# A change to a kernel

A Trainium2 kernel in raw Bass. Each change is traced through the code before it is run; then its result is given, and at the end why.

## The kernel

This version passes the check below. Parts that the changes do not touch are left out, as marked.

~~~python
import concourse.bass as bass
# ... lines 2 to 8 stand in the diff
    x_t: bass.AP,
    w_pack: bass.AP,
    a_nat: bass.AP,
    b_nat: bass.AP,
    b1: bass.AP,
    ids: bass.AP,
    kinds_g: bass.AP,
    out: bass.AP,
    sizes,
):
    fp32 = mybir.dt.float32
    bf16 = mybir.dt.bfloat16
    f32r = mybir.dt.float32r
    i32 = mybir.dt.int32
    ALU = mybir.AluOpType
    ACT = mybir.ActivationFunctionType
    B, S, D, L, R, A = sizes
    P = 128
    NS = S // P
    ND = D // P
# ... lines 29 to 35 stand in the diff
    K = TH + 2
    F0 = 64
    M = 128
    DZ = D + 2
    NEG = -1e30
    BIG = 1e38
    LOG2E = 1.4426950408889634
    ROUND = 12582912.0
    LN2_HI = 0.693359375
    LN2_LO = -2.12194440e-4
# ... lines 46 to 52 stand in the diff
    ONE_TWO = struct.unpack("<f", struct.pack("<I", 0x3F803F80))[0]
    NUDGE_TWO = struct.unpack("<f", struct.pack("<I", 0x38B538B5))[0]
    ctx = ExitStack()
    with ctx:
        def sb(name, shape, dt=fp32):
            return ctx.enter_context(nc.sbuf_tensor(name, shape, dt))
        def sem(name):
            return ctx.enter_context(nc.semaphore(name))
        x1 = sb("x1", [P, B, NS, DZ])
        xT = sb("xT", [P, RING, ND, S])
# ... lines 63 to 78 stand in the diff
        ident = sb("ident", [P, P])
        identb = sb("identb", [P, P], bf16)
        ones = sb("ones", [P, P])
        spare = sb("spare", [P, 1])
        own = sb("own", [L * R, L])
        fold = sb("fold", [L * R, L, A])
        biasL = sb("biasL", [L + 1, M])
        hot = sb("hot", [L + 1, 2, B])
        bias = sb("bias", [P, B])
        ids_i = sb("ids_i", [L, 2, B], i32)
        ids_f = sb("ids_f", [L, 2, B])
        part = sb("part", [P, 1])
        low = sb("low", [F0, 1])
        sign = sb("sign", [F0, 1])
        tab = sb("tab", [L, S])
        tab_j = sb("tab_j", [L, S])
        tab_a = sb("tab_a", [L, 1])
        tab_b = sb("tab_b", [L, 1])
        forbidden = sb("forbidden", [G, NT])
        rounds = sb("rounds", [G, 2])
        cnt = sb("cnt", [P, B, NS])
        kindr_i = sb("kindr_i", [G, NG], i32)
        kindr = sb("kindr", [G, NG])
# ... lines 102 to 115 stand in the diff
        rz = sb("rz", [P, 2, NS])
        lB = w_in[:, 0:ND * L * R].rearrange("p (c k) -> p c k", c=ND)
        at = ND * L * R
        w1 = w_in[:, at:at + ND * A].rearrange("p (c a) -> p c a", c=ND)
        at += ND * A
        lAT = w_in[:, at:at + L * ND * R].rearrange("p (l c r) -> p l c r", l=L, c=ND)
        at += L * ND * R
        embT = w_in[:, at:at + ND * L].rearrange("p (c l) -> p c l", c=ND)
        at += ND * L
        v2 = w_in[:, at:at + 1]
        psum = ctx.enter_context(nc.psum_tensor("psum", [P, 8, 512], fp32))
        bank = [psum[:, i, :] for i in range(8)]
        proj_ps = [bank[2], bank[3], bank[0]]
        lora_ps = [bank[4], bank[5], bank[1]]
        score_ps = [bank[6], bank[7]]
        turn_ps = bank[6]
        arg_ps = [bank[0], bank[1]]
# ... lines 133 to 135 left out
        b_loaded = sem("b_loaded")
# ... lines 137 to 158 left out
        hB_ready = sem("hB_ready")
        rB_ready = sem("rB_ready")
        wallB_ready = sem("wallB_ready")
        tT_ones = sem("tT_ones")
        link_d = sem("link_d")
        w_selected = sem("w_selected")
        projected = sem("projected")
        th_ready = sem("th_ready")
        tanh_ready = sem("tanh_ready")
        t_ready = sem("t_ready")
        lora_done = sem("lora_done")
        scored = sem("scored")
        x1_ready = sem("x1_ready")
        carried = sem("carried")
        x1_pool = sem("x1_pool")
        row = sem("row")
        n_link = sem("n_link")
# ... lines 176 to 188 stand in the diff
        yl_ready = sem("yl_ready")
        pooled = sem("pooled")
        z_ready = sem("z_ready")
        r_ready = sem("r_ready")
# ... lines 193 to 202 stand in the diff
            else:
                eng.wait_ge(x1_ready, b - pool_adds(b) + 1)
        def wait_x1(eng, b):
            if on_pool(b):
                eng.wait_ge(x1_pool, pool_adds(b) + 1)
            else:
                eng.wait_ge(x1_ready, b - pool_adds(b) + 1)
        @block.sync
        def _(sp):
            def load_xT(b, n):
                if b >= RING:
                    sp.wait_ge(projected, b + n - RING)
                sp.dma_start(xT[:, b % RING:b % RING + n, :, :], x_t[:, b:b + n, :, :]
                             ).then_inc(xT_loaded[b // 2 % (RING // 2)], 16)
            def load_x(b):
                sp.dma_start(x1[:, b:b + 2, :, 0:D].rearrange("p b c d -> p (b c) d"),
                             x_n[:, b:b + 2, :, :].rearrange("p b c d -> p (b c) d")
                             ).then_inc(x_loaded[b // 2], 16)
# ... lines 221 to 231 stand in the diff
            load_xT(2, 2)
            load_x(0)
            for b in range(4, B, 2):
                load_xT(b, 2)
# ... lines 236 to 250 stand in the diff
            for k in range(V):
                sp.wait_ge(stored[k], 16 * (B // V + (k == (B - 1) % V)))
        @block.gpsimd
        def _(pool):
            done = [0]
            def const(ins):
                done[0] += 1
                ins.then_inc(consts, 1)
                pool.wait_ge(consts, done[0])
            const(nc.gpsimd.memset(ones[:], 1.0))
            nc.gpsimd.affine_select(out=ident[:], in_=ones[:], compare_op=ALU.is_equal, fill=0.0, base=0,
                                    pattern=[[-1, P]], channel_multiplier=1).then_inc(ident_ready, 1)
            const(nc.gpsimd.affine_select(out=own[:], in_=ones[0:L * R, 0:L], compare_op=ALU.is_ge, fill=0.0, base=0,
# ... lines 264 to 268 left out
            nc.gpsimd.memset(strip[:], 0.0).then_inc(strip_clear, 1)
# ... lines 270 to 273 left out
            const(nc.gpsimd.memset(low[:], 0.0))
            for k, (of_a, of_b) in enumerate(((1.0, 1.0), (-1.0, float(S)))):
                for dst, value in ((tab_a, of_a), (tab_b, of_b)):
                    ins = nc.gpsimd.affine_select(out=dst[:], in_=dst[:], compare_op=ALU.not_equal, fill=value, base=-k,
                                                  pattern=[[0, 1]], channel_multiplier=1)
                const(ins)
            nc.gpsimd.tensor_scalar(tab[:], tab_j[:], tab_a[:], tab_b[:], ALU.mult, ALU.add).then_inc(tab_ready, 1)
            nc.gpsimd.affine_select(out=low[:], in_=low[:], compare_op=ALU.not_equal, fill=1.0, base=-(K - 1),
                                    pattern=[[0, 1]], channel_multiplier=1)
            const(nc.gpsimd.affine_select(out=sign[:], in_=ones[0:F0, 0:1], compare_op=ALU.is_ge, fill=0.0, base=-R,
                                          pattern=[[0, 1]], channel_multiplier=1))
            const(nc.gpsimd.affine_select(out=sign[:], in_=sign[:], compare_op=ALU.is_ge, fill=0.0, base=2 * R - 1,
                                          pattern=[[0, 1]], channel_multiplier=-1))
            const(nc.gpsimd.tensor_tensor(low[:], low[:], sign[:], ALU.add))
            nc.gpsimd.tensor_scalar(sign[:], low[:], -2.0, 1.0, ALU.mult, ALU.add).then_inc(signs_ready, 1)
            nc.gpsimd.memset(x1[:, 0:B // 2, :, D:DZ], 1.0)
            nc.gpsimd.memset(x1[:, B // 2:B, :, D:DZ], 1.0).then_inc(tails_ready, 1)
            for t, value in ((0, 1.0), (1, 0.0), (2, 2.0)):
                nc.gpsimd.memset(forbidden[:, t:t + 1], value)
            nc.gpsimd.memset(rounds[:, 0:1], ROUND)
            nc.gpsimd.memset(rounds[:, 1:2], -ROUND).then_inc(tails_ready, 1)
            def language(b):
                return pool.value_load(ids_i[0:1, 0, b:b + 1], min_val=0, max_val=L - 1)
            def select(b, lang):
                if b >= V:
                    pool.wait_ge(projected, b - V + 1)
                nc.gpsimd.tensor_copy(wsel[:, b % V, :, :], wall[:, bass.ds(lang, 1), :, :].rearrange("p a c n -> p (a c) n")
# ... lines 301 to 314 stand in the diff
                nc.gpsimd.affine_select(out=mask[:, t, c, :], in_=mask[:, t, c, :], compare_op=compare, fill=NEG,
                                        base=base, pattern=[[step, S]], channel_multiplier=-step).then_inc(mask_ready, 1)
            def add_lora(b):
                k = pool_adds(b)
                pool.wait_ge(carried, k + 1)
                pool.wait_ge(x_loaded[b // 2], 16)
                nc.gpsimd.tensor_tensor(x1[:, b, :, 0:D], carry[:, k % 2, :].rearrange("p (c d) -> p c d", c=NS), x1[:, b, :, 0:D],
                                        ALU.add).then_inc(x1_pool, 1)
            pool.wait_ge(ids_loaded, 16)
            first = language(0)
            pool.wait_ge(wall_ready, 3)
# ... lines 326 to 335 stand in the diff
                if b == 9:
                    nc.gpsimd.affine_select(out=identb[:], in_=ones[:], compare_op=ALU.is_equal, fill=0.0, base=0,
                                            pattern=[[-1, P]], channel_multiplier=1).then_inc(ident_ready, 1)
                if b == 10:
                    nc.gpsimd.memset(mask[:].rearrange("p t c n -> p (t c n)").bitcast(fp32), NUDGE_TWO).then_inc(mask_ready, 1)
                    pool.wait_ge(mask_ready, 1)
                if 11 <= b < 11 + NT * NS:
# ... lines 343 to 352 stand in the diff
        def _(pe):
            def language(b):
                return pe.value_load(ids_i[0:1, 0, b:b + 1], min_val=0, max_val=L - 1)
            def kind_of(b):
                return pe.value_load(ids_i[0:1, 1, b:b + 1], min_val=0, max_val=NT - 1)
            def project(b):
                if b % 2 == 0:
                    pe.wait_ge(xT_loaded[b // 2 % (RING // 2)], 16 * (b // RING + 1))
                pe.wait_ge(w_selected, b + 1)
                if b >= 3:
                    pe.wait_ge(tanh_ready, b - 2)
                    pe.wait_ge(t_ready, b - 2)
                for c in range(ND):
                    last = nc.tensor.matmul(proj_ps[b % 3][:, 0:S], wsel[:, b % V, c, :], xT[:, b % RING, c, :],
                                            start=(c == 0), stop=(c == ND - 1))
                last.then_inc(projected, 1)
            def expand(b, lang):
                pe.wait_ge(t_ready, b + 1)
                if b >= 3:
                    wait_bank(pe, b - 3)
                for s in range(NS):
                    last = nc.tensor.matmul(lora_ps[b % 3][:, s * D:(s + 1) * D], tT[:, b % V, s * P:(s + 1) * P],
                                            wallB[:, bass.ds(lang, 1), :].rearrange("p a n -> p (a n)"), start=True, stop=True)
# ... lines 376 to 395 stand in the diff
                    pe.wait_ge(t_ready, B - 2)
                    pe.wait_ge(tanh_ready, B - 2)
                if b == 1:
                    wait_bank(pe, B - 3)
                if b >= 2:
                    pe.wait_ge(q_ready, b - 1)
                nc.tensor.matmul(arg_ps[b % 2][:, :], identb[:],
# ... lines 403 to 410 stand in the diff
                pe.wait_ge(yl_ready, b + 1)
                if b == 0:
                    pe.wait_ge(tanh_ready, B)
                    pe.wait_ge(t_ready, B)
                if b == 1:
                    wait_bank(pe, B - 1)
                if FREED_BY[b] is not None:
                    pe.wait_ge(o_ready, FREED_BY[b] + 1)
                elif SLOTS[b] == 2:
                    pe.wait_ge(f_ready, 2)
                    pe.wait_ge(g_ready, 2)
                for j in range(NS):
# ... lines 423 to 429 stand in the diff
            pe.wait_ge(w_loaded, 16)
            for c in range(ND):
                last = nc.tensor.matmul(bank[0][0:L * R, 0:A], lB[:, c, :], w1[:, c, :], start=(c == 0), stop=(c == ND - 1))
            last.then_inc(G_done, 1)
            for c in range(ND):
                last = nc.tensor.matmul(bank[1][0:L, 0:A], embT[:, c, :], w1[:, c, :], start=(c == 0), stop=(c == ND - 1))
            last.then_inc(bias_mm, 1)
            pe.wait_ge(a_loaded, 16)
            pe.wait_ge(G_ready, 1)
            for c in range(ND):
                nc.tensor.matmul(bank[2 + c][:, 0:L * A], a_in[:, c * P:(c + 1) * P],
                                 fold[:].rearrange("k l a -> k (l a)"), start=True, stop=True).then_inc(folded, 1)
            pe.wait_ge(bias_in, 2)
# ... lines 443 to 445 left out
            for c in range(NS):
                last = nc.tensor.matmul(bank[1][:, 192 + c * B:192 + (c + 1) * B], tab[0:NT, c * P:(c + 1) * P], hot[0:NT, 1, :],
                                        start=True, stop=True)
            last.then_inc(bias_mm, 1)
            keep_warm(3)
            pe.wait_ge(strip_ready, 2)
            langs, kinds = [], []
            for b in range(B - 1):
                project(b)
                if B - 7 <= b < B - 4:
                    langs.append(language(b + 4))
                elif B - 4 <= b < B - 2:
                    kinds.append(kind_of(b - B + 4))
                if b == 2:
                    pe.wait_ge(wallB_ready, 1)
                    pe.wait_ge(tT_ones, 1)
                if b >= 2:
# ... lines 463 to 469 stand in the diff
            score(B - 3)
            argument(0, kinds[0])
            expand(B - 2, langs[1])
            score(B - 1)
            expand(B - 1, langs[2])
            argument(1, kinds[1])
            for b in range(B):
# ... lines 477 to 488 stand in the diff
            act.dma_start(biasL[L:L + 1, F0:F0 + A], b1).then_inc(b1_loaded, 16)
            act.dma_start(kindr_i[:], kinds_g).then_inc(kinds_loaded, 16)
            act.wait_ge(w_loaded, 16)
            for k in range(REP):
                last = nc.scalar.copy(wall[:, :, :, k * R:(k + 1) * R], lAT)
            last.then_inc(wall_ready, 1)
# ... lines 495 to 504 stand in the diff
                           ).then_inc(bias_ready, 1)
            act.wait_ge(bias_ready, 1)
            act.wait_ge(tT_ones, 1)
            act.wait_ge(tails_ready, 3)
            def high_t(b):
                act.wait_ge(projected, b + 1)
                if b >= V:
                    act.wait_ge(lora_done, b - V + 1)
                nc.scalar.copy(tT[0:TH, b % V, :], proj_ps[b % 3][0:TH, 0:S]).then_inc(th_ready, 1)
            def squash(b):
                if b >= 2 * V:
                    act.wait_ge(scored, b // 2 * 2 - 2 * V + 2)
                h = b % 2
# ... lines 518 to 543 stand in the diff
                if b >= V:
                    act.wait_ge(pooled, b - V + 1)
                nc.scalar.activation(q[:, b % V, :, :].rearrange("p c n -> p (c n)"), arg_ps[b % 2][:], ACT.Exp, scale=LN2
                                     ).then_inc(q_ready, 1)
            def take(b):
                k = pool_adds(b)
                act.wait_ge(lora_done, b + 1)
                if k >= 2:
                    act.wait_ge(x1_pool, k - 1)
                nc.scalar.copy(carry[:, k % 2, :], lora_ps[b % 3][:]).then_inc(carried, 1)
            for b in range(B):
                high_t(b)
# ... lines 556 to 582 stand in the diff
            def link(ins):
                linked[0] += 1
                ins.then_inc(link_d, 1)
                dve.wait_ge(link_d, linked[0])
            nc.vector.memset(biasL[:], 0.0).then_inc(bias_in, 1)
            link(nc.vector.memset(hot[:], 1.0))
            nc.vector.memset(pre[:, :, 0:1], -BIG)
            nc.vector.memset(suf[:, :, S:S + 1], -BIG)
            nc.vector.memset(tT[:].bitcast(fp32), 1.0).then_inc(tT_ones, 1)
            nc.vector.memset(wallB[:].bitcast(fp32), 0.0).then_inc(rB_ready, 1)
            dve.wait_ge(G_done, 1)
            dve.wait_ge(ident_ready, 3)
            nc.vector.tensor_tensor(fold[:], bank[0][0:L * R, 0:A].rearrange("p (l a) -> p l a", l=1).to_broadcast([L * R, L, A]),
                                    own[:].rearrange("p (l a) -> p l a", a=1).to_broadcast([L * R, L, A]), ALU.mult
                                    ).then_inc(G_ready, 1)
            dve.wait_ge(ids_loaded, 16)
            link(nc.vector.tensor_copy(ids_f[:], ids_i[:]))
            nc.vector.tensor_scalar(hot[0:L, :, :], ids_f[:], part[0:L, :], None, ALU.is_equal)
            dve.wait_ge(bias_mm, 1)
            nc.vector.tensor_copy(biasL[0:L, F0:F0 + A], bank[1][0:L, 0:A]).then_inc(bias_in, 1)
            for c in range(ND):
                dve.wait_ge(folded, c + 1)
                if c == 0:
                    dve.wait_ge(tails_ready, 1)
                nc.vector.tensor_tensor(wall[:, :, c, F0:F0 + A], bank[2 + c][:, 0:L * A].rearrange("p (l a) -> p l a", l=L),
# ... lines 608 to 618 stand in the diff
                                        ALU.subtract).then_inc(t_ready, 1)
            def add_lora(b):
                dve.wait_ge(x_loaded[b // 2], 16)
                dve.wait_ge(lora_done, b + 1)
                nc.vector.tensor_tensor(x1[:, b, :, 0:D], lora_ps[b % 3][:].rearrange("p (c d) -> p c d", c=NS),
                                        x1[:, b, :, 0:D], ALU.add).then_inc(x1_ready, 1)
            def caps(n):
                if n == 0:
                    dve.wait_ge(kinds_loaded, 16)
                    dve.wait_ge(tails_ready, 3)
                    link(nc.vector.tensor_copy(kindr[:], kindr_i[:]))
                elif n == 1:
                    link(nc.vector.tensor_tensor(cap[:], kindr[:].rearrange("p (t g) -> p t g", t=1).to_broadcast([G, NT, NG]),
                                                 forbidden[:].rearrange("p (t g) -> p t g", g=1).to_broadcast([G, NT, NG]),
                                                 ALU.is_equal))
# ... lines 634 to 671 stand in the diff
            dve.wait_ge(tT_ones, 1)
            for b in range(B):
# ... lines 674 to 692 stand in the diff
                    dve.wait_ge(stored[b % V], 16 * (b // V))
                for j in range(NS):
                    last = nc.vector.scalar_tensor_tensor(o[:, b % V, j, :], pool_ps[SLOTS[b]][:, j, 0:D], rz[:, b % 2, j:j + 1],
                                                          x1[:, b, j, 0:D], ALU.mult, ALU.add)
                    if j == NS - 1 or b == B - 1:
                        last.then_inc(o_ready, 1)
# ... lines 699 to 708 stand in the diff
                if SLOTS[b] < SLOTS[b + 1]:
                    z_ps = psum[:, 2 + 2 * SLOTS[b]:6 + 2 * SLOTS[b], D]
                    ins = nc.vector.tensor_tensor(zc[:].rearrange("p b c -> p (b c)"), z_ps,
                                                  cnt[:, b:b + 2, :].rearrange("p b c -> p (b c)"), ALU.mult)
                else:
# ... lines 714 to 735 stand in the diff
            for b in range(B - 2, B):
                k += 1
                output(b, k)
_NAMES = ['x', 'itok_B_0_2', 'itok_B_0_3', 'L0_cond_lora_A', 'L0_cond_lora_B', 'L0_cond_lang_embed',
          'L1_cond_W1', 'L1_cond_b1', 'L1_cond_v']
def laid_out(inputs, np):
    x, kind, lang, lA, lB, emb, w1, b1, v = (np.asarray(inputs[n]) for n in _NAMES)
    B, S, D = x.shape
    L, R, _ = lA.shape
    A = w1.shape[1]
    P = 128
    ND = D // P
    arrays = {
        "x_n": x.reshape(B, S // P, P, D).transpose(2, 0, 1, 3),
        "x_t": x.reshape(B, S, ND, P).transpose(3, 0, 2, 1),
        "w_pack": np.concatenate([
            lB.reshape(L, ND, P, R).transpose(2, 1, 0, 3).reshape(P, -1),
            w1.reshape(ND, P, A).transpose(1, 0, 2).reshape(P, -1),
            lA.reshape(L, R, ND, P).transpose(3, 0, 2, 1).reshape(P, -1),
            emb.reshape(L, ND, P).transpose(2, 1, 0).reshape(P, -1),
            np.concatenate([v, v]).reshape(P, 1),
        ], axis=1),
        "a_nat": lA.reshape(L * R, D),
        "b_nat": np.concatenate([lB.transpose(2, 0, 1).reshape(R, L * D)] * 3 + [emb.reshape(1, L * D)] * 2
# ... lines 760 to 766 stand in the diff
    import numpy as _np
    import concourse.bacc as _bacc
    from concourse import mybir as _mybir
    from concourse.bass_utils import run_bass_kernel_spmd as _run
    nc = _bacc.Bacc("TRN2", target_bir_lowering=False, num_devices=1)
    arrays, sizes = laid_out(inputs, _np)
    B, S, D = sizes[:3]
    args = [nc.dram_tensor(f"in_{k}", a.shape, _mybir.dt.from_np(a.dtype), kind="ExternalInput").ap() for k, a in arrays.items()]
    out = nc.dram_tensor("out", (128, B, S // 128, D), _mybir.dt.float32, kind="ExternalOutput").ap()
    lora_prompt_pool_kernel(nc, *args, out, sizes)
    r = _run(nc, [{f"in_{k}": a for k, a in arrays.items()}], core_ids=[0])
    y = _np.asarray(r.results[0]["out"])
    return _np.ascontiguousarray(y.transpose(1, 2, 0, 3).reshape(B, S, D))
~~~

## The check

Each version is built for the chip and then run in the instruction-level simulator with its race detector on. The run must end, and the outputs must be finite and agree with the reference within bounds. A version can fail by a data race, a semaphore race, a deadlock, NaN or inf, wrong values, a read of memory that it has not written, or a refusal by the build. The simulator fills memory that was never written with NaN and refuses most reads of bytes that still belong to an earlier tile. The race detector takes semaphore waits and drains, with what follows from them, as order. Queue order serves between TensorE's matmuls and transposes, except in the row-tile case below; on another engine it does not order a compute instruction's write after an earlier compute instruction's read, whatever the distance. It also counts as data races, when nothing orders them, two engines on one PSUM bank and 32-partition quadrant, reads included; two matmuls from different row tiles of one tiling mode into one bank and quadrant; and two Pool instructions in which different Q7 cores both read or both write the same 16 partitions, the cores being counted from each operand's start partition. A wait on an engine's compute instruction covers its earlier compute instructions. Most reads of SBUF or PSUM bytes last written under another tensor's name are refused, padding included.

## Change 1, to the kernel above

~~~diff
--- before.py
+++ after.py
@@ -2,7 +2,10 @@
 from concourse import mybir
 from contextlib import ExitStack
 import struct
-G = 16
+SIZE = (8, 24)
+FIRST = (0, 8)
+G = max(SIZE)
+MOVED = 8
 def lora_prompt_pool_kernel(
     nc: bass.Bass,
     x_n: bass.AP,
@@ -29,7 +32,9 @@
     NT = 3
     V = 4
     RING = 8
-    NG = B // G
+    NG = len(SIZE)
+    NR = 16
+    VY = 8
     REP = 3
     TL = (REP - 1) * R
     TH = REP * R
@@ -46,7 +51,8 @@
     LN2 = 0.6931471805599453
     NUDGE = 6e-5 / LN2
     R0 = 10
-    LAST_ON_POOL = 24
+    LEAD = 4
+    ON_POOL = [b for b in range(B) if b % 2 == 1 and b < 16 or b == 19]
     SLOTS = [b % 2 if b < R0 else (b - R0) % 3 for b in range(B)]
     FREED_BY = [max([a for a in range(b) if SLOTS[a] == SLOTS[b]], default=None) for b in range(B)]
     MINUS_TWO = struct.unpack("<f", struct.pack("<I", 0xBF80BF80))[0]
@@ -63,16 +69,16 @@
         tanh = sb("tanh", [2 * A, V, S])
         tT = sb("tT", [P, V, S], f32r)
         q = sb("q", [P, V, NS, S], f32r)
-        yh = sb("yh", [P, V, NS, DZ], f32r)
-        yl = sb("yl", [P, V, NS, DZ], f32r)
+        yh = sb("yh", [P, VY, NS, DZ], f32r)
+        yl = sb("yl", [P, VY, NS, DZ], f32r)
         o = sb("o", [P, V, NS, D])
         w_in = sb("w_in", [P, ND * L * R + ND * A + L * ND * R + ND * L + 1])
         a_in = sb("a_in", [L * R, D])
-        b_in = sb("b_in", [K, L * D])
+        b_in = o[0:K, 2:4, :, :].rearrange("p v c d -> p (v c d)")
         wall = sb("wall", [P, L, ND, M])
         wsel = sb("wsel", [P, V, ND, M])
         hB = sb("hB", [K, L * D], f32r)
-        rB = sb("rB", [K, L * D])
+        rB = o[0:K, 0:2, :, :].rearrange("p v c d -> p (v c d)")
         wallB = sb("wallB", [P, L, D], f32r)
         strip = sb("strip", [P, G - 2 + P])
         mask = sb("mask", [P, NT, NS, S], bf16)
@@ -102,14 +108,16 @@
         cap = sb("cap", [G, NT, NG])
         n_row = sb("n_row", [G, NG, S])
         f_row = sb("f_row", [G, NG, S])
+        s_row = sb("s_row", [G, S])
+        l_row = sb("l_row", [G, S])
         g_row = sb("g_row", [G, NG, S])
         pre = sb("pre", [G, NG, S + 1])
         suf = sb("suf", [G, NG, S + 1])
         m_row = sb("m_row", [G, NG, 2, S])
         n_part = sb("n_part", [G, NG, 2, S], bf16)
         m_part = sb("m_part", [G, NG, 2, S], bf16)
-        n_arg = sb("n_arg", [P, G, S], bf16)
-        m_arg = sb("m_arg", [P, G, S], bf16)
+        n_arg = sb("n_arg", [P, NR, S], bf16)
+        m_arg = sb("m_arg", [P, NR, S], bf16)
         g_col = sb("g_col", [P, NG, NS, G])
         zc = sb("zc", [P, 2, NS])
         carry = sb("carry", [P, 2, NS * D])
@@ -176,13 +184,15 @@
         n_whole = sem("n_whole")
         m_whole = sem("m_whole")
         parts_link = sem("parts_link")
+        s_copied = sem("s_copied")
+        rest_link = sem("rest_link")
         f_ready = sem("f_ready")
         g_row_ready = sem("g_row_ready")
         g_turned = sem("g_turned")
         g_ready = sem("g_ready")
         n_ready = sem("n_ready")
         m_ready = sem("m_ready")
-        moved = [sem(f"moved{k}") for k in range(3)]
+        moved = [sem(f"moved{k}") for k in range(B // MOVED)]
         arg_ready = sem("arg_ready")
         q_ready = sem("q_ready")
         yh_ready = sem("yh_ready")
@@ -193,10 +203,14 @@
         o_ready = sem("o_ready")
         stored = [sem(f"stored{k}") for k in range(V)]
         block = ctx.enter_context(nc.Block())
+        def group(b):
+            return 1 if b >= FIRST[1] else 0
+        def local(b):
+            return b - FIRST[group(b)]
         def on_pool(b):
-            return b % 2 == 1 and b < LAST_ON_POOL
+            return b in ON_POOL
         def pool_adds(b):
-            return min(b, LAST_ON_POOL) // 2
+            return len([a for a in ON_POOL if a < b])
         def wait_bank(eng, b):
             if on_pool(b):
                 eng.wait_ge(carried, pool_adds(b) + 1)
@@ -221,11 +235,12 @@
             def store(b):
                 sp.wait_ge(o_ready, b + 1)
                 sp.dma_start(out[:, b, :, :], o[:, b % V, :, :]).then_inc(stored[b % V], 16)
-            def move(ready, part_of, g, dst, p0, first, rows, arrived):
+            def move(ready, part_of, b, dst, p0):
+                g = group(b)
                 sp.wait_ge(ready, g + 1)
                 for k in range(2):
-                    sp.dma_start(dst[p0 + k:p0 + k + 1, first:first + rows, :], part_of[first:first + rows, g, k, :]
-                                 ).then_inc(moved[arrived], 16)
+                    sp.dma_start(dst[p0 + k:p0 + k + 1, b % NR:b % NR + MOVED, :],
+                                 part_of[local(b):local(b) + MOVED, g, k, :]).then_inc(moved[b // MOVED], 16)
             sp.dma_start(w_in[:], w_pack).then_inc(w_loaded, 16)
             sp.dma_start(ids_i[:], ids).then_inc(ids_loaded, 16)
             load_xT(0, 2)
@@ -236,15 +251,18 @@
                 load_x(b - 2)
             load_x(B - 2)
             sp.wait_ge(arg_clear, 7)
-            move(n_ready, n_part, 0, n_arg, 0, 0, G, 0)
-            move(m_ready, m_part, 0, m_arg, 2, 0, G, 0)
+            move(n_ready, n_part, 0, n_arg, 0)
+            move(m_ready, m_part, 0, m_arg, 2)
             for b in range(B - 1):
                 store(b)
-                if b == G // 2 - 1 or b == G - 1:
-                    first = 0 if b < G // 2 else G // 2
-                    sp.wait_ge(arg_ready, first + G // 2)
-                    move(n_ready, n_part, 1, n_arg, 0, first, G // 2, 1 + 2 * first // G)
-                    move(m_ready, m_part, 1, m_arg, 2, first, G // 2, 1 + 2 * first // G)
+                if b == 0:
+                    move(n_ready, n_part, MOVED, n_arg, 0)
+                if b == 2:
+                    move(m_ready, m_part, MOVED, m_arg, 2)
+                if b in (MOVED - 1, 2 * MOVED - 1):
+                    sp.wait_ge(arg_ready, b + 1)
+                    move(n_ready, n_part, b + 1 + MOVED, n_arg, 0)
+                    move(m_ready, m_part, b + 1 + MOVED, m_arg, 2)
             for j in range(NS):
                 sp.wait_ge(o_ready, B + j)
                 sp.dma_start(out[:, B - 1, j, :], o[:, (B - 1) % V, j, :]).then_inc(stored[(B - 1) % V], 16)
@@ -301,14 +319,25 @@
                                       ).then_inc(w_selected, 1)
             def n_parts(g):
                 pool.wait_ge(n_whole, g + 1)
-                nc.gpsimd.tensor_copy(n_part[:, g, 0, :], n_row[:, g, :]).then_inc(parts_link, 1)
+                of = slice(0, SIZE[g])
+                nc.gpsimd.tensor_copy(n_part[of, g, 0, :], n_row[of, g, :]).then_inc(parts_link, 1)
                 pool.wait_ge(parts_link, 2 * g + 1)
-                nc.gpsimd.tensor_tensor(n_part[:, g, 1, :], n_row[:, g, :], n_part[:, g, 0, :], ALU.subtract).then_inc(n_ready, 1)
+                nc.gpsimd.tensor_tensor(n_part[of, g, 1, :], n_row[of, g, :], n_part[of, g, 0, :], ALU.subtract).then_inc(n_ready, 1)
+            def rest(g):
+                pool.wait_ge(s_copied, 1)
+                of = slice(0, SIZE[g])
+                nc.gpsimd.tensor_scalar(f_row[of, g, :], n_row[of, g, :], -LN2_HI, None, ALU.mult).then_inc(rest_link, 1)
+                pool.wait_ge(rest_link, 1)
+                nc.gpsimd.tensor_tensor(f_row[of, g, :], f_row[of, g, :], s_row[of, :], ALU.add).then_inc(rest_link, 1)
+                nc.gpsimd.tensor_scalar(l_row[of, :], n_row[of, g, :], -LN2_LO, None, ALU.mult).then_inc(rest_link, 1)
+                pool.wait_ge(rest_link, 3)
+                nc.gpsimd.tensor_tensor(f_row[of, g, :], f_row[of, g, :], l_row[of, :], ALU.add).then_inc(f_ready, 1)
             def m_parts(g):
                 pool.wait_ge(m_whole, g + 1)
-                nc.gpsimd.tensor_copy(m_part[:, g, 0, :], m_row[:, g, 1, :]).then_inc(parts_link, 1)
+                of = slice(0, SIZE[g])
+                nc.gpsimd.tensor_copy(m_part[of, g, 0, :], m_row[of, g, 1, :]).then_inc(parts_link, 1)
                 pool.wait_ge(parts_link, 2 * g + 2)
-                nc.gpsimd.tensor_tensor(m_part[:, g, 1, :], m_row[:, g, 1, :], m_part[:, g, 0, :], ALU.subtract).then_inc(m_ready, 1)
+                nc.gpsimd.tensor_tensor(m_part[of, g, 1, :], m_row[of, g, 1, :], m_part[of, g, 0, :], ALU.subtract).then_inc(m_ready, 1)
             def mask_part(n):
                 c, t = n // NT, n % NT
                 compare, base, step = ((ALU.is_ge, -c * P, 1), (ALU.is_ge, c * P, -1), (ALU.not_equal, c * P, -1))[t]
@@ -326,10 +355,10 @@
             for b in range(B):
                 select(b, first if b == 0 else language(b))
                 if 2 <= b < 6:
-                    part_of = slice((b - 2) * (G // 4), (b - 1) * (G // 4))
+                    part_of = slice((b - 2) * (NR // 4), (b - 1) * (NR // 4))
                     nc.gpsimd.memset(n_arg[:, part_of, :].rearrange("p g n -> p (g n)").bitcast(fp32), MINUS_TWO).then_inc(arg_clear, 1)
                 if 6 <= b < 9:
-                    part_of = ((0, 5), (5, 10), (10, G))[b - 6]
+                    part_of = ((0, 5), (5, 10), (10, NR))[b - 6]
                     pool.wait_ge(arg_zero, 1)
                     nc.gpsimd.memset(m_arg[0:2, part_of[0]:part_of[1], :].rearrange("p g n -> p (g n)").bitcast(fp32), ONE_TWO
                                      ).then_inc(arg_clear, 1)
@@ -343,10 +372,11 @@
                     mask_part(b - 11)
                 if b >= 8 and on_pool(b - 7):
                     add_lora(b - 7)
-                if b == G + 7:
+                if b == 18:
                     n_parts(0)
-                if b == G + 14:
+                if b == 20:
                     m_parts(0)
+            rest(1)
             n_parts(1)
             m_parts(1)
         @block.tensor
@@ -376,20 +406,21 @@
                 last.then_inc(lora_done, 1)
             def score(b):
                 pe.wait_ge(tanh_ready, b + 1)
-                k = b // 2 % (G // 2)
-                nc.tensor.matmul(score_ps[b // G][:, 0:S], strip[:, G - 2 - 2 * k:G - 2 - 2 * k + P], tanh[:, b // 2 % V, :],
-                                 start=(k == 0), stop=(k == G // 2 - 1)).then_inc(scored, 2)
+                g, k = group(b), local(b) // 2
+                nc.tensor.matmul(score_ps[g][:, 0:S], strip[:, G - 2 - 2 * k:G - 2 - 2 * k + P], tanh[:, b // 2 % V, :],
+                                 start=(k == 0), stop=(k == SIZE[g] // 2 - 1)).then_inc(scored, 2)
             def keep_warm(n):
                 for _ in range(n):
                     nc.tensor.matmul(bank[7][:, 0:P], ones[:], ones[:], start=True, stop=True)
             def turn_g(g):
                 pe.wait_ge(g_row_ready, g + 1)
+                n = SIZE[g]
                 for s in range(NS):
-                    last = nc.tensor.transpose(turn_ps[:, s * G:(s + 1) * G], g_row[:, g, s * P:(s + 1) * P], ident[0:G, 0:G])
+                    last = nc.tensor.transpose(turn_ps[:, s * n:(s + 1) * n], g_row[0:n, g, s * P:(s + 1) * P], ident[0:n, 0:n])
                 last.then_inc(g_turned, 1)
             def argument(b, kind):
-                if b in (0, G, G + G // 2):
-                    pe.wait_ge(moved[(0, G, G + G // 2).index(b)], 64)
+                if b % MOVED == 0:
+                    pe.wait_ge(moved[b // MOVED], 64)
                 if b == 0:
                     pe.wait_ge(mask_ready, 1 + NT * NS)
                     pe.wait_ge(ident_ready, 4)
@@ -403,8 +434,8 @@
                                  mask[:, bass.ds(kind, 1), :, :].rearrange("p a c n -> p (a c n)"),
                                  start=True, stop=False)
                 for s in range(NS):
-                    last = nc.tensor.matmul(arg_ps[b % 2][:, s * S:(s + 1) * S], n_arg[:, b % G, s * P:(s + 1) * P],
-                                            m_arg[:, b % G, :], start=False, stop=(s == NS - 1))
+                    last = nc.tensor.matmul(arg_ps[b % 2][:, s * S:(s + 1) * S], n_arg[:, b % NR, s * P:(s + 1) * P],
+                                            m_arg[:, b % NR, :], start=False, stop=(s == NS - 1))
                 last.then_inc(arg_ready, 1)
             def pool_rows(b):
                 pe.wait_ge(q_ready, b + 1)
@@ -423,7 +454,7 @@
                     for s in range(NS):
                         for k, part_y in enumerate((yh, yl)):
                             last = nc.tensor.matmul(pool_ps[SLOTS[b]][:, j, 0:DZ], q[:, b % V, s, j * P:(j + 1) * P],
-                                                    part_y[:, b % V, s, :], start=(s + k == 0), stop=(s + k == NS))
+                                                    part_y[:, b % VY, s, :], start=(s + k == 0), stop=(s + k == NS))
                 last.then_inc(pooled, 1)
             pe.wait_ge(consts, 1)
             keep_warm(5)
@@ -463,7 +494,7 @@
                     expand(b - 2, language(b - 2))
                 if b >= 3 and b % 2 == 1:
                     score(b - 2)
-                if b == G + 7:
+                if b == 15:
                     turn_g(0)
             project(B - 1)
             expand(B - 3, langs[0])
@@ -477,12 +508,12 @@
                 pool_rows(b)
                 if b + 2 < B:
                     argument(b + 2, kind_of(b + 2))
-                if b == 4:
+                if b == 2:
                     turn_g(1)
         @block.scalar
         def _(act):
             act.dma_start(a_in[:], a_nat).then_inc(a_loaded, 16)
-            act.dma_start(b_in[:], b_nat).then_inc(b_loaded, 16)
+            act.dma_start(b_in, b_nat).then_inc(b_loaded, 16)
             act.wait_ge(consts, 1)
             nc.scalar.activation(spare[:], ones[:, 0:1], ACT.Tanh)
             act.wait_ge(bias_in, 1)
@@ -495,10 +526,10 @@
             act.wait_ge(strip_clear, 1)
             for h in range(2):
                 nc.scalar.copy(strip[h * A:(h + 1) * A, G - 2 + h:G - 1 + h], v2[h * A:(h + 1) * A, :]).then_inc(strip_ready, 1)
-            nc.scalar.activation(m_arg[:].rearrange("p g n -> p (g n)").bitcast(fp32), ones[:, 0:1].to_broadcast([P, G * S // 2]),
+            nc.scalar.activation(m_arg[:].rearrange("p g n -> p (g n)").bitcast(fp32), ones[:, 0:1].to_broadcast([P, NR * S // 2]),
                                  ACT.Copy, scale=0.0).then_inc(arg_zero, 1)
             act.wait_ge(b_loaded, 16)
-            nc.scalar.copy(hB[:], b_in[:]).then_inc(hB_ready, 1)
+            nc.scalar.copy(hB[:], b_in).then_inc(hB_ready, 1)
             act.wait_ge(bias_mm, 2)
             nc.scalar.copy(bias[:], bank[1][:, 128:128 + B]).then_inc(bias_ready, 1)
             nc.scalar.copy(cnt[:].rearrange("p b c -> p c b"), bank[1][:, 192:192 + NS * B].rearrange("p (c b) -> p c b", c=NS)
@@ -518,26 +549,30 @@
                 nc.scalar.activation(tanh[h * A:(h + 1) * A, b // 2 % V, :], proj_ps[b % 3][F0:F0 + A, 0:S], ACT.Tanh,
                                      bias=bias[F0:F0 + A, b:b + 1]).then_inc(tanh_ready, 1)
             def whole(g):
-                act.wait_ge(scored, (g + 1) * G)
-                nc.scalar.activation(n_row[:, g, :], score_ps[g][0:G, 0:S], ACT.Identity, bias=rounds[:, 0:1], scale=LOG2E
+                act.wait_ge(scored, FIRST[g] + SIZE[g])
+                of = slice(0, SIZE[g])
+                nc.scalar.activation(n_row[of, g, :], score_ps[g][of, 0:S], ACT.Identity, bias=rounds[of, 0:1], scale=LOG2E
                                      ).then_inc(n_link, 1)
                 act.wait_ge(n_link, g + 1)
-                nc.scalar.activation(n_row[:, g, :], n_row[:, g, :], ACT.Identity, bias=rounds[:, 1:2]).then_inc(n_whole, 1)
+                nc.scalar.activation(n_row[of, g, :], n_row[of, g, :], ACT.Identity, bias=rounds[of, 1:2]).then_inc(n_whole, 1)
+                if g == 1:
+                    nc.scalar.copy(s_row[of, :], score_ps[g][of, 0:S]).then_inc(s_copied, 1)
             def grow(g):
                 act.wait_ge(f_ready, g + 1)
-                nc.scalar.activation(g_row[:, g, :], f_row[:, g, :], ACT.Exp).then_inc(g_row_ready, 1)
+                nc.scalar.activation(g_row[0:SIZE[g], g, :], f_row[0:SIZE[g], g, :], ACT.Exp).then_inc(g_row_ready, 1)
             def column(g):
                 act.wait_ge(g_turned, g + 1)
-                nc.scalar.copy(g_col[:, g, :, :].rearrange("p c b -> p (c b)"), turn_ps[:, 0:NS * G]).then_inc(g_ready, 1)
+                n = SIZE[g]
+                nc.scalar.copy(g_col[:, g, :, 0:n], turn_ps[:, 0:NS * n].rearrange("p (c b) -> p c b", c=NS)).then_inc(g_ready, 1)
             def high_y(b):
-                if b % G == 0:
-                    act.wait_ge(g_ready, b // G + 1)
+                if b in FIRST:
+                    act.wait_ge(g_ready, group(b) + 1)
                 wait_x1(act, b)
-                if b >= V:
-                    act.wait_ge(pooled, b - V + 1)
+                if b >= VY:
+                    act.wait_ge(pooled, b - VY + 1)
                 for s in range(NS):
-                    last = nc.scalar.activation(yh[:, b % V, s, :], x1[:, b, s, :], ACT.Copy,
-                                                scale=g_col[:, b // G, s, b % G:b % G + 1])
+                    last = nc.scalar.activation(yh[:, b % VY, s, :], x1[:, b, s, :], ACT.Copy,
+                                                scale=g_col[:, group(b), s, local(b):local(b) + 1])
                 last.then_inc(yh_ready, 1)
             def powers(b):
                 act.wait_ge(arg_ready, b + 1)
@@ -556,27 +591,26 @@
                 squash(b)
                 if b >= 3 and on_pool(b - 3):
                     take(b - 3)
-                if b == G + 2:
+                if b == 10:
                     whole(0)
-                if b == G + 6:
+                if b == 14:
                     grow(0)
-                if b == G + 8:
+                if b == 16:
                     column(0)
-                if b >= G + 9 and b % 2 == 1 and b < B - 1:
-                    high_y((b - G - 9) // 2)
+                if b >= 17 and b % 2 == 1:
+                    high_y((b - 17) // 2)
             powers(0)
             powers(1)
-            high_y(3)
             whole(1)
             for b in range(B):
                 if b + 2 < B:
                     powers(b + 2)
-                if b + 4 < B:
-                    high_y(b + 4)
-                if b == 3:
+                if b == 1:
                     grow(1)
-                if b == 5:
+                if b == 2:
                     column(1)
+                if b >= 2 and b + 6 < B:
+                    high_y(b + 6)
         @block.vector
         def _(dve):
             linked = [0]
@@ -608,11 +642,11 @@
                                         w1[:, c:c + 1, :].to_broadcast([P, L, A]), ALU.add).then_inc(wall_ready, 1)
             dve.wait_ge(b_loaded, 16)
             dve.wait_ge(signs_ready, 1)
-            nc.vector.tensor_scalar(rB[:], b_in[:], low[0:K, :], None, ALU.mult).then_inc(rB_ready, 1)
+            nc.vector.tensor_scalar(rB, b_in, low[0:K, :], None, ALU.mult).then_inc(rB_ready, 1)
             dve.wait_ge(hB_ready, 1)
             dve.wait_ge(rB_ready, 2)
             nc.vector.scalar_tensor_tensor(wallB[0:K, :, :].rearrange("p l d -> p (l d)"), hB[:].bitcast(fp32),
-                                           sign[0:K, :], rB[:], ALU.mult, ALU.add).then_inc(wallB_ready, 1)
+                                           sign[0:K, :], rB, ALU.mult, ALU.add).then_inc(wallB_ready, 1)
             def low_t(b):
                 dve.wait_ge(th_ready, b + 1)
                 nc.vector.tensor_tensor(tT[TL:TH, b % V, :], proj_ps[b % 3][TL:TH, 0:S], tT[TL:TH, b % V, :].bitcast(fp32),
@@ -634,38 +668,41 @@
                 else:
                     link(nc.vector.tensor_scalar(cap[:], cap[:], -2 * BIG, BIG, ALU.mult, ALU.add))
             def fraction(g, n):
+                of = slice(0, SIZE[g])
                 if n == 0:
                     dve.wait_ge(n_whole, g + 1)
-                    nc.vector.scalar_tensor_tensor(f_row[:, g, :], n_row[:, g, :], -LN2_HI, score_ps[g][0:G, 0:S],
+                    nc.vector.scalar_tensor_tensor(f_row[of, g, :], n_row[of, g, :], -LN2_HI, score_ps[g][of, 0:S],
                                                    ALU.mult, ALU.add).then_inc(row, 1)
                 else:
-                    dve.wait_ge(row, 4 * g + 1)
-                    nc.vector.scalar_tensor_tensor(f_row[:, g, :], n_row[:, g, :], -LN2_LO, f_row[:, g, :], ALU.mult, ALU.add
+                    dve.wait_ge(row, 1)
+                    nc.vector.scalar_tensor_tensor(f_row[of, g, :], n_row[of, g, :], -LN2_LO, f_row[of, g, :], ALU.mult, ALU.add
                                                    ).then_inc(f_ready, 1)
             def maximum(g, n):
-                n_g = n_row[:, g, :]
+                z, of = SIZE[g], slice(0, SIZE[g])
+                n_g = n_row[of, g, :]
                 if n == 0:
-                    nc.vector.tensor_tensor_scan(pre[:, g, 1:S + 1], n_g, cap[:, 0, g:g + 1].to_broadcast([G, S]), -BIG,
+                    dve.wait_ge(n_whole, g + 1)
+                    nc.vector.tensor_tensor_scan(pre[of, g, 1:S + 1], n_g, cap[of, 0, g:g + 1].to_broadcast([z, S]), -BIG,
                                                  ALU.max, ALU.min).then_inc(row, 1)
                 elif n == 1:
-                    nc.vector.tensor_tensor_scan(suf[:, g, S - 1::-1], n_row[:, g, ::-1], cap[:, 1, g:g + 1].to_broadcast([G, S]),
+                    nc.vector.tensor_tensor_scan(suf[of, g, S - 1::-1], n_row[of, g, ::-1], cap[of, 1, g:g + 1].to_broadcast([z, S]),
                                                  -BIG, ALU.max, ALU.min).then_inc(row, 1)
                 elif n == 2:
-                    dve.wait_ge(row, 4 * g + 3)
-                    nc.vector.tensor_tensor(m_row[:, g, 0, :], pre[:, g, 0:S], suf[:, g, 1:S + 1], ALU.max).then_inc(row, 1)
+                    dve.wait_ge(row, 3 * g + 3)
+                    nc.vector.tensor_tensor(m_row[of, g, 0, :], pre[of, g, 0:S], suf[of, g, 1:S + 1], ALU.max).then_inc(row, 1)
                 else:
-                    dve.wait_ge(row, 4 * g + 4)
-                    nc.vector.scalar_tensor_tensor(m_row[:, g, 1, :], n_g, cap[:, 2, g:g + 1], m_row[:, g, 0, :],
+                    dve.wait_ge(row, 3 * g + 4)
+                    nc.vector.scalar_tensor_tensor(m_row[of, g, 1, :], n_g, cap[of, 2, g:g + 1], m_row[of, g, 0, :],
                                                    ALU.min, ALU.max).then_inc(m_whole, 1)
             def low_y(b, s):
                 if b >= B:
                     return
                 if s == 0:
                     dve.wait_ge(yh_ready, b + 1)
-                    if b >= V:
-                        dve.wait_ge(pooled, b - V + 1)
-                ins = nc.vector.scalar_tensor_tensor(yl[:, b % V, s, :], x1[:, b, s, :],
-                                                     g_col[:, b // G, s, b % G:b % G + 1], yh[:, b % V, s, :].bitcast(fp32),
+                    if b >= VY:
+                        dve.wait_ge(pooled, b - VY + 1)
+                ins = nc.vector.scalar_tensor_tensor(yl[:, b % VY, s, :], x1[:, b, s, :],
+                                                     g_col[:, group(b), s, local(b):local(b) + 1], yh[:, b % VY, s, :].bitcast(fp32),
                                                      ALU.mult, ALU.subtract)
                 if s == NS - 1:
                     ins.then_inc(yl_ready, 1)
@@ -674,19 +711,17 @@
                 low_t(b)
                 if 4 <= b < 7:
                     caps(b - 4)
-                if b in (G + 4, G + 5):
-                    fraction(0, b - G - 4)
-                if G + 6 <= b < G + 10:
-                    maximum(0, b - G - 6)
-                if b in (G + 11, G + 13):
+                if b in (12, 13):
+                    fraction(0, b - 12)
+                if 14 <= b < 18:
+                    maximum(0, b - 14)
+                if b >= 19 and b % 2 == 1:
                     for s in range(NS):
-                        low_y((b - G - 11) // 2, s)
+                        low_y((b - 19) // 2, s)
                 if b >= 2 and not on_pool(b - 2):
                     add_lora(b - 2)
             add_lora(B - 2)
             add_lora(B - 1)
-            for s in range(NS):
-                low_y(2, s)
             def divide(b, k):
                 dve.wait_ge(r_ready, k)
                 if b >= V:
@@ -699,10 +734,12 @@
             def output(b, k):
                 dve.wait_ge(pooled, b + 1)
                 nc.vector.tensor_tensor(zc[:, b % 2, :], pool_ps[SLOTS[b]][:, :, D], cnt[:, b, :], ALU.mult).then_inc(z_ready, 1)
-                low_y(b + 3, 0)
+                if b + LEAD >= FIRST[1]:
+                    low_y(b + LEAD, 0)
                 dve.wait_ge(z_ready, k)
                 nc.vector.reciprocal(rz[:, b % 2, :], zc[:, b % 2, :]).then_inc(r_ready, 1)
-                low_y(b + 3, 1)
+                if b + LEAD >= FIRST[1]:
+                    low_y(b + LEAD, 1)
                 divide(b, k)
             def output_pair(b, k):
                 dve.wait_ge(pooled, b + 2)
@@ -714,22 +751,23 @@
                     for a in (b, b + 1):
                         ins = nc.vector.tensor_tensor(zc[:, a % 2, :], pool_ps[SLOTS[a]][:, :, D], cnt[:, a, :], ALU.mult)
                 ins.then_inc(z_ready, 1)
-                low_y(b + 3, 0)
+                low_y(b + LEAD, 0)
                 dve.wait_ge(z_ready, k)
                 nc.vector.reciprocal(rz[:], zc[:]).then_inc(r_ready, 1)
-                low_y(b + 3, 1)
+                low_y(b + LEAD, 1)
                 divide(b, k)
                 divide(b + 1, k)
                 for s in range(NS):
-                    low_y(b + 4, s)
+                    low_y(b + LEAD + 1, s)
             k = 0
             for b in range(R0):
+                if b == 1:
+                    for s in range(NS):
+                        low_y(FIRST[1] - 1, s)
                 k += 1
                 output(b, k)
-                if b in (1, 2):
-                    fraction(1, b - 1)
-                if 2 <= b < 6:
-                    maximum(1, b - 2)
+                if b < 4:
+                    maximum(1, b)
             for b in range(R0, B - 2, 2):
                 k += 1
                 output_pair(b, k)
@@ -760,7 +798,7 @@
                                 , axis=0),
         "b1": b1.reshape(1, A),
         "ids": np.broadcast_to(np.stack([lang, kind]), (L, 2, B)),
-        "kinds_g": kind.reshape(B // G, G).T,
+        "kinds_g": np.stack([np.resize(kind[f:f + n], G) for f, n in zip(FIRST, SIZE)], axis=1),
     }
     return {k: np.ascontiguousarray(a) for k, a in arrays.items()}, (B, S, D, L, R, A)
 def kernel(**inputs):
~~~

### Trace

1. The diff, hunk by hunk.
- Constants: G=16 becomes max(8,24)=24; SIZE, FIRST and MOVED=8 are new. NG=2, NR=16, VY=8.
- ON_POOL = {1,3,...,15,19}, 9 entries; LEAD=4.
- yh and yl have 8 slots. b_in and rB become views of o: slots 2:4 and 0:2, rows 0:K.
- s_row and l_row are new; n_arg and m_arg have 16 rows; moved has B/8 = 4 semaphores.
- SP: move() per 8 items. Pool: n_parts, rest, m_parts by size.
- PE: score and turn_g by group, argument by `MOVED` and `NR`; turn_g(0) at b==15, turn_g(1) at 2.
- ACT: whole, grow, column, high_y retimed. DVE: fraction, maximum, low_y retimed; kinds_g rebuilt.

2. Sizes. B // V, the old 24 limit and G=16 with NG=2 give B=32, and S=256 from NS=2 and one bank of 2*S=512. D=256 and ND=2, since lora_ps slices s*D fill 512. K=TH+2 and F0=64, so K<64. b_in is [K, L*D]; the view of o[0:K, 2:4] holds 2*2*256=1024 elements, so L*D=1024 needs L=4. The rearranged wallB view "p l d -> p (l d)" must match rB; biasL, w_in and `ids` use L generically. L is not printed. bank[1][0:L], columns 0:L*A of one bank and `part_of` do not fix L. kinds have NT=3 and own has L*R rows at most 128. L=4 would fit exactly, and the view looks chosen for it.

3. Do the o views race with the output? b_in is read by ACT hB copy and DVE rB; rB is read by the DVE wallB op, which increments wallB_ready. The first write of o is divide(0) on DVE into slot 0. It waits r_ready and, earlier, pooled>=1. PE waits wallB_ready>=1 before expand and pooled comes much later, so the rB read is ordered. Slot 2 (b_in) was read by DVE rB (rB_ready 2 waited by DVE itself) and by ACT hB (hB_ready waited by DVE). Both close. Name: b_in is now bytes of tensor o, written by the ACT DMA under o and read under o. Rows 0:K only; output writes all 128 partitions before the store. Closed.

4. Group 0 scores. score(b) runs for odd b: b=1..7 gives group 0, local//2 = 0..3, start at k=0, stop at k=3, into bank 7-1=6. Group 1: b=9..31, k=0..11, bank 7. The strip slice begins at G-2-2k = 22-2k, last 0, and strip width is G-2+P = 150; 22+128=150 fits. v2 sits at column G-2+h = 22, 23, so output rows are 2k and 2k+1. Correct. scored totals 8 at group 0 and 32 at the end. whole(0) waits 8, whole(1) waits 8+24=32.

5. Is whole(0) at ACT b=10 reachable? scored 8 needs score(7), issued in the PE loop at b=9 after project(9). project(9) needs tanh_ready>=7 and t_ready>=7, both earlier. squash(10) needs projected 11, so ACT at 10 already follows PE b=9's iteration. The bank 6 read by ACT and DVE: do they overlap? fraction(0,0) on DVE waits n_whole>=1, which follows ACT's bank read. Then turn_g(0) writes bank 6 after g_row_ready, after f_ready, after fraction. Closed. keep_warm uses bank 7 before score group 1 in PE order.

6. turn_g(0) at PE b==15 needs g_row_ready 1: grow(0) at ACT b=14 after squash(14), needing projected 15 (PE b=14) and f_ready 1 from DVE at b=13. DVE at 13: low_t(13) needs th_ready 14, and add_lora(11) is on pool. DVE b=12 runs add_lora(10), needing lora_done 11 from PE iteration 12. All precede PE 15. ACT take(11) at b=14 needs lora_done 12, from PE 13. Column(0) at ACT b=16: g_turned 1 from PE 15. high_t(16) needs projected 17. No cycle.

7. Bank 6 afterwards: turn_ps is bank 6; column 0 reads it. turn_g(1) comes later at b==2 after pool_rows(2), argument(4). pool_ps is not printed; z_ps "2 + 2*SLOTS" means slot s uses banks 2+2s and 3+2s, so slot 2 is banks 6 and 7, and first used at b=R0+2=12. PE waits `f_ready 2` and `g_ready 2` there for FREED_BY None. But bank 7's readers are now ACT whole(1) (s_row copy) only; f_ready 2 on Pool comes after s_copied, so ACT's reads are covered. Bank 6: g_ready 2 covers the column read.

8. cap: caps run at DVE 4..6 with kindr [G, NG] =[24,2], kinds_g shape stack of two 24-vectors on axis 1 gives (24,2). np.resize(kind[0:8],24) repeats, finite. forbidden [24,NT]. rounds [24,2]. Fine. maximum reads cap[of, t, g:g+1] with partitions 0:z.

9. row counts: fraction(0,0) gives 1. maximum(0): pre 2, suf 3, waits 3*0+3=3, m_row 4, waits 4. Group 1: pre 5, suf 6, waits 6, then 7, waits 7. Match. For group 1 fraction is on Pool. f_ready: DVE gives 1, Pool gives 2; fraction(0) completes before Pool's rest(1)? rest(1) waits s_copied, which follows ACT grow(0)'s wait on f_ready 1. Ordered. rest_link values 1, 2, 3: wait 1, then add (2) and mult (3), wait 3 covers both. Pool in place: the add reads f_row and s_row; partitions 0:24 for all, same cores. n_row read on Pool without a wait on n_whole: s_copied follows on ACT, and a wait covers ACT's earlier ones. Does Pool f_row[1] mult overlap another? No.

10. l_row: second tensor_scalar writes l_row while nothing reads it. Pool's n_parts(0) at b==18 waits n_whole 1. m_parts(0) at b==20 waits m_whole 1: DVE b=17. parts_link: n 1, m 2, n 3, m 4; waits 2g+1, 2g+2. Match. Pool 20 select waits projected 17. Pool's add_lora(b-7) at b=20: 13; b=22: 15; b=26: 19. `on_pool(b-7)` for b>=8 up to 31 covers 1..24; yes.

11. carry slots: take(b) for k>=2 waits x1_pool k-1. take(19) has k=8. ACT at b=22; waits x1_pool 7, i.e. add of b=13, Pool iteration 20. Pool 20 needs projected 17 and m_whole 1, and Pool mask_part work. ACT 20: take(17)? not on pool. ACT at 18 takes 15, k=7, waiting x1_pool 6 (b=11, Pool 18). Pool 18 needs n_whole 1 and projected 15. Fine. PE project(b) needs w_selected b+1, Pool select ahead with V=4: Pool 20 precedes PE 20, so Pool b=18 n_parts needs ACT b=10. No cycle.

12. DVE add_lora off pool: b=17 at DVE 19, then 16, 18, 20, 21... x1_ready value is b - pool_adds(b)+1, increments in b order. b=19 skipped: b=20: 20-9+1=12; non-pool below 20: 0,2,..,18 is 10, plus 17 is 11, so 12. Correct.

13. high_y at ACT b>=17 odd: (b-17)//2 gives 0..7 at 17..31. high_y(0) waits g_ready 1; wait_x1(7) needs x1_pool 8 entries: pool_adds(7)=3, +1=4. After the loop, b>=2: high_y(8..31). high_y(8) at b=2 after column(1) (g_ready 2) and waits pooled 8-8+1=1. At b=2, powers(4) already waits arg_ready 5. PE emits argument(4) after pool_rows(2), giving pooled 3. high_y(b+6) waits pooled b-1: fine. pool_rows(8) waits yl_ready 9.

14. low_y order: loop b=19..31 odd gives 0..6; b==1 gives low_y(7); output(b) with b+4>=8 starts at b=4 giving 8. b=4..9 gives 8..13; pairs at 10 give 14, 15; to 28: 32 stops. All 0..31 once, ascending. output(8): pooled 9; low_y(12) needs yh_ready 13: ACT high_y(12) at b=6 after powers(8), arg_ready 9, issued after pool_rows(6). pool_rows(10) needs yl 11: low_y(10) in output(6) after pooled 7. pair 10 waits pooled 12, needing yl 12 from output(7), done. Pair 12: pooled 14, low_y(13) in output(9). Pair 14: pooled 16, low_y(15) in pair 10. Closed.

15. grow(1) at ACT b=1: needs f_ready 2 from Pool rest, which needs s_copied, done. PE turn_g(1) at b=2 needs g_row_ready 2; ACT reaches it after powers(3), arg_ready 4, issued after pool_rows(1). column(1) at b=2 after powers(4), argument(4) issued before turn_g(1). pool_rows(0..2) need yl 3, done. Bank 6 at turn_g(1): slots 0/1 only. Closed. maximum(1,n) in output loop waits n_whole 2.

16. Moves. First move b=0 after the load loop: arg_clear 7, rows 0:8, source local 0..7 group 0. At store 0: move b=8, rows 8:16, local 0, group 1, n_ready 2; moved[1]. m after store(2): Pool m_parts(1) needs maximum(1) finished, DVE after output(3). Does output(3) need store? divide waits stored only for b>=V=4; maximum(1,3) is after output(3). SP waits m_ready 2 after store(2): store(3) delayed only. output(4) not needed before maximum(1,3). PE argument(8) after pool_rows(6). pooled 4 suffices for output(3). No cycle. After b=7: arg_ready 8, move b=16 into rows 0:8, local 8..15; after b=15: move 24, rows 8:16, local 16..23. argument(16) after pool_rows(14): SP at store(7), needs arg_ready 8. argument(24) issued after pool_rows(22) needs store(15). Each moved gets 4*16=64. Closed.

17. Warning on HBM/SBUF: moves at b=8 write rows initialised by arg_clear; n_part padding unread. g_col[:, g, :, 0:n] read local<n. ident[0:n,0:n] fine. Transposes write turn_ps columns to 48. n_part rows 8:24 group 0 unread. m_arg memset parts (0,5),(5,10),(10,16) hold. A transpose clears bits only in bank 6; group 0 scoring there is finished.

18. Numerics: Pool computes (n*-LN2_HI)+s, then adds n*-LN2_LO. n*LN2_HI is short-bit exact (0.693359375), so (n*-LN2_HI)+s matches the fused form. Space: removed b_in and rB 8 KiB; yh, yl add 4*2*258*4*2 = 16.5 KB; s_row, l_row 2 KB; small extras (pre/suf unchanged). Net growth is about 10.7 KB and the total cannot be formed.

19. Bank conflict check: score group 1 into bank 7 by PE while ACT reads bank 6: different. DVE fraction(0) reads bank 6 at b=12 while PE writes 7. whole(1) ACT reads bank 7 while PE writes arg banks 0 and 1. Reads of n_row by Pool and DVE together are only reads; n_parts(1) on Pool reads n_row cleanly. WAR on yl slots: low_y(b) waits pooled b-7. WAR on q unchanged.

20. Forecast: the orderings traced all close. The riskiest new access is o's bytes serving as b_in and rB, closed by `dve.wait_ge(hB_ready, 1)` with pooled behind wallB_ready. Remaining doubt is the space total and omitted lines. A pass is forecast.

Verdict before the run: it passes the check (chance of passing: 77 in 100).

### Result

The version passed the check.

## Why change 1 passed

A near version deadlocked:

~~~text
DeadlockException: Deadlock detected!
simulate(): machine quiescent with 5 timeline(s) still parked — deadlock:
  Core 0: ACT is stuck at I-3066 (EventSemaphore, just before kernel.py:574): x1_pool (Sem157) is 9 and must be >= 10. Everything found on this core that adds to it has run; PL I-765 (TensorTensor, kernel.py:350) is the last in program order.
  Core 0: PL is stuck at I-3644 (EventSemaphore, just after kernel.py:340): barrier_Pool_Activation_PE_DVE_SP_gather (Sem96) is 0 and must be >= 4. ACT I-3635 (Drain, just after kernel.py:581) would add 1, but comes 32 instructions after I-3066, where ACT is stuck; 3 more instructions would add to it.
[cut]
~~~

From that version to this one:

~~~diff
--- before.py
+++ after.py
@@ -53,5 +53,5 @@
     R0 = 10
     LEAD = 4
-    ON_POOL = [b for b in range(B) if b % 2 == 1 and b < 16 or b % 8 == 3 and b >= 16]
+    ON_POOL = [b for b in range(B) if b % 2 == 1 and b < 16 or b == 19]
     SLOTS = [b % 2 if b < R0 else (b - R0) % 3 for b in range(B)]
     FREED_BY = [max([a for a in range(b) if SLOTS[a] == SLOTS[b]], default=None) for b in range(B)]
~~~

The easiest place to break was the new `ON_POOL` list against the Pool loop. Pool adds a row only through `if b >= 8 and on_pool(b - 7):` inside `for b in range(B)`. With B = 32 it reaches rows 1 to 24, and no Pool add follows the loop.

DVE skips every row in `ON_POOL`. ACT's `high_y` calls `wait_x1`, which asks for `pool_adds(b) + 1`. Every listed row must therefore be at most 24.

This version lists 1, 3, ..., 15 and 19, nine rows. Row 19 is added at Pool b = 26 as the ninth increment, and `pool_adds(19) + 1` is 9. Later rows belong to DVE: row 20 waits for `x1_ready` 20 - 9 + 1 = 12, and it is the twelfth DVE row.

The near version's `b % 8 == 3 and b >= 16` lists 19 and 27. Row 27 would need Pool b = 34, so nobody adds it. `high_y(27)` asks for 9 + 1 = 10. The message shows exactly this: `x1_pool` is 9, must be at least 10, and every instruction that adds to it has run. The parked wait is the one in `high_y(27)`: the message puts it on ACT, where the only other waits on `x1_pool`, in `take`, ask for at most 8, and `wait_x1` asks for 10 for row 27 alone. The rule that a wait needs enough increments comes from the code and the message.

On a chip. No chip run of this version is shown, and a pass in the simulator leaves that open.

The trace in hindsight. Step 10 decided it: "`on_pool(b-7)` for b>=8 up to 31 covers 1..24; yes" contains row 19. It did not set row 19's wait value, 9, beside the nine adds.

False words:
- Step 12, "b=17 at DVE 19, then 16, 18": row 16 is added at DVE b = 18, before row 17. Its count of 12 for row 20 is right.
- Step 13, "wait_x1(7) needs x1_pool 8 entries": it needs 4, as the same line then computes.
- Step 18, "about 10.7 KB": 16512 + 2048 - 8192 is 10368 bytes, and `g_col` (128) and `strip` (32) make 10528, with L = 4.

Step 2's L = 4 is inferred, and steps 3 and 18 rest on it. Step 7 infers `pool_ps` from `z_ps`, its definition being left out. The result settles the space doubt and the `o` views for this build and simulator.

To carry over. When a change alters which rows an engine handles and the work is issued at a fixed lag inside a loop, check that the largest listed row plus the lag is still inside the loop, and compare the last wait value with the number of increments issued.
